# A change to a kernel

A Trainium2 kernel in raw Bass. Each change is traced through the code before it is run; then its result is given, and at the end why.

## The inputs

From the reference program:

~~~python
kernel_name = 'mk_lm_tower_d1_tok_ids256_r4_1782e4'
~~~

The reference program's inputs, by name, type and shape:

~~~text
x: int32 [64, 200]
L0_tok_item_emb: float32 [50001, 64]
L0_tok_pos_emb: float32 [200, 64]
L0_tok_ln0_w: float32 [64]
L0_tok_ln0_b: float32 [64]
L0_tok_cw: float32 [2, 101, 64, 2]
L0_tok_fln_w: float32 [2, 64]
L0_tok_fln_b: float32 [2, 64]
L0_tok_d1_w: float32 [2, 64, 256]
L0_tok_d1_b: float32 [2, 256]
L0_tok_d2_w: float32 [2, 256, 64]
L0_tok_d2_b: float32 [2, 64]
L0_tok_iln_w: float32 [2, 64]
L0_tok_iln_b: float32 [2, 64]
L0_attn_Wq: float32 [64, 512]
L0_attn_Wk: float32 [64, 512]
L0_attn_Wv: float32 [64, 512]
L0_attn_Wo: float32 [512, 64]
L0_ffn_Wr: float32 [64, 8]
L0_ffn_br: float32 [8]
L0_ffn_ln_g: float32 [8, 64]
L0_ffn_ln_b: float32 [8, 64]
L0_ffn_W1: float32 [8, 64, 256]
L0_ffn_b1: float32 [8, 256]
L0_ffn_W2: float32 [8, 256, 64]
L0_ffn_b2: float32 [8, 64]
~~~

## The kernel

This version passes the check below. Parts that the changes do not touch are left out, as marked.

~~~python
from contextlib import ExitStack
import concourse.bass as bass
from concourse import mybir
F32 = mybir.dt.float32
F16 = mybir.dt.float16
I32 = mybir.dt.int32
ALU = mybir.AluOpType
ACT = mybir.ActivationFunctionType
AX_X = mybir.AxisListType.X
RMAX = bass.bass_isa.ReduceOp.max
BATCH = 64
SEQ = 200
HID = 64
DFF = 256
HEADS = 8
# ... lines 16 to 20 left out
TILES = 2 * BATCH
GT = 8
GROUPS = TILES // GT
NC = GT // 2 * S
PT_ = 4
PAIRS = BATCH // 2
AHEAD = 2
# ... lines 28 to 34 left out
def need(eng, sem, value):
    if not (isinstance(value, int) and value <= 0):
        eng.wait_ge(sem, value)
def late(g):
    return not isinstance(g, int) or g >= 2
def first(g):
    return isinstance(g, int) and g == 0
def pipelined(eng, count, unroll, stages):
# ... lines 43 to 48 left out
    def one(step, phase):
        for stage, k in stages:
            if isinstance(step, int) and not 0 <= step - k < count:
                continue
            stage(step - k, (phase - k) % unroll)
    for step in range(start):
        one(step, step % unroll)
# ... lines 56 to 60 left out
    for step in range(start + rounds * unroll, count + lag):
        one(step, step % unroll)
def build(nc, x, emb, pos, ln0_w, ln0_b, cw, fln_w, fln_b, d1_w, d1_b, d2_w, d2_b, iln_w, iln_b,
# ... lines 64 to 67 left out
    def sem(name):
        if name not in names:
            names[name] = ctx.enter_context(nc.semaphore(name))
        return names[name]
# ... lines 72 to 76 left out
    with ctx:
# ... lines 78 to 91 left out
        AS = sb(ctx, "AS", [P, HEADS, HID], F16)
        BS = sb(ctx, "BS", [P, HEADS, HID], F16)
# ... lines 94 to 103 left out
        with ExitStack() as st:
# ... lines 105 to 113 left out
            WX = sb(st, "WX", [HID, 3, HEADS * HID])
            WXT = sb(st, "WXT", [HID, 3, HEADS, 2, HID])
            WO = sb(st, "WO", [HID, HEADS, HID])
            AN = sb(st, "AN", [P, HEADS, HID])
            BN = sb(st, "BN", [P, HEADS, HID])
# ... lines 119 to 126 left out
            TP = pb(st, "TP", [HID, 3, HEADS, HID])
            AP_ = pb(st, "AP_", [P, HEADS, HID])
            BP_ = pb(st, "BP_", [P, HEADS, HID])
# ... lines 130 to 137 left out
            def _(sp):
                small = sem("small_loads")
                n = 0
                with nc.allow_non_contiguous_dma(reason="small parameters"):
                    sp.dma_start(IDX[:], x.rearrange("b (u s) -> s (b u)", u=2)).then_inc(sem("ids_loaded"), 16)
                    todo = [
# ... lines 144 to 152 left out
                        (WO[:], wo.rearrange("(m h) d -> m h d", h=HEADS)),
# ... lines 154 to 193 left out
            def _(pool):
# ... lines 195 to 202 left out
                for g in range(GROUPS):
                    pool.wait_ge(sem(f"gathered{g}"), 16 * GT)
            @block.scalar
            def _(act):
# ... lines 207 to 210 left out
                for g in range(GROUPS):
# ... lines 212 to 214 left out
            def _(pe):
# ... lines 216 to 220 left out
                for i in range(3):
                    for h in range(HEADS):
                        last = nc.tensor.transpose(TP[:, i, h, :], WX[:, i, h::HEADS], EYE[0:HID, 0:HID])
                last.then_inc(sem("wx_transposed"), 1)
                pe.wait_ge(sem("wxt_ready"), 6)
                for h in range(HEADS):
                    last = nc.tensor.matmul(AP_[:, h, :], WXT[:, 0, h, :, :], WXT[:, 1, h, 0, :], start=True, stop=True)
                last.then_inc(sem("a_done"), 1)
                for h in range(HEADS):
# ... lines 230 to 237 left out
            def _(dve):
# ... lines 239 to 247 left out
                for l in range(LAYERS):
                    dve.wait_ge(sem("kernel_summed"), l + 1)
                    link(nc.vector.tensor_copy(KERN[:, l, :], KP[:, l, 0:LAGS]))
                    link(nc.vector.tensor_scalar(KERN[:, l, S - 1:S], KERN[:, l, S - 1:S], 1.0, None, ALU.add))
                    nc.vector.tensor_scalar(KERN[:, l, :], KERN[:, l, :], GAIN[:, l:l + 1], None,
                                            ALU.mult).then_inc(sem("kernel_ready"), 1)
                    link(nc.vector.tensor_scalar(CBIAS[:, l, :], CW0[:, l, :, 0], 1.0, None, ALU.add))
# ... lines 255 to 258 left out
                nc.vector.tensor_tensor(B1S[:], B1S[:], B1P[:], ALU.add)
# ... lines 260 to 283 left out
                def centre(g, b):
# ... lines 285 to 287 left out
                    nc.vector.tensor_tensor(xv, xv, POS[:].unsqueeze(1).broadcast_to([S, GT // 2, 2, HID]),
                                            ALU.add).then_inc(sem("pos_added"), 1)
# ... lines 290 to 292 left out
                    nc.vector.scalar_tensor_tensor(CEN[b][:], SUM[b][:].unsqueeze(2).broadcast_to([S, GT, HID]),
                                                   -1.0 / HID, xg, ALU.mult, ALU.add).then_inc(sem("n_cen"), 1)
                def scale(g, b):
# ... lines 296 to 303 left out
                    link(v.tensor_scalar(SS[:], SS[:], EPS_TOK, None, ALU.add))
                    link(v.tensor_scalar(RS[:].bitcast(I32), SS[:].bitcast(I32), -0.5, float(0x5F3759DF), ALU.mult, ALU.add))
                    for _ in range(4):
                        link(v.tensor_tensor(RT[:], RS[:], RS[:], ALU.mult))
                        link(v.scalar_tensor_tensor(RT[:], RT[:], -0.5, SS[:], ALU.mult, ALU.mult))
                        link(v.scalar_tensor_tensor(RS[:], RT[:], 1.5, RS[:], ALU.add, ALU.mult))
                    v.tensor_tensor(X[0:S, g * GT:(g + 1) * GT, :], CEN[b][:],
                                    RS[:].unsqueeze(2).broadcast_to([S, GT, HID]), ALU.mult)
                for g in range(GROUPS + 1):
                    if g < GROUPS:
# ... lines 314 to 317 left out
        for l in range(LAYERS):
            with ExitStack() as lay:
                with ExitStack() as st:
# ... lines 321 to 326 left out
                    def _(sp):
                        def load(g, b):
                            need(sp, sem("conv_mm"), cb + g - NT + 1 if not isinstance(g, int) or g >= NT else 0)
# ... lines 330 to 351 left out
                    def _(dve):
                        def store(g, b):
                            dve.wait_ge(sem("conv_mm"), cb + g + 1)
                            nc.vector.tensor_tensor(
                                Z[0:S, :, g * CH:(g + 1) * CH].rearrange("s t c -> s c t"), YP[b][:],
                                CBIAS[:, l, g * CH:(g + 1) * CH].unsqueeze(2).broadcast_to([S, CH, TILES]),
                                ALU.add).then_inc(sem("conv_out"), 1)
                        for g in range(CSTEPS):
                            store(g, g % NT)
                with ExitStack() as st:
# ... lines 362 to 375 left out
                    gb = l * GROUPS
                    last_layer = l == LAYERS - 1
                    count = AHEAD if last_layer else GROUPS
                    @block.vector
                    def _(dve):
                        def centre(k, src, g, b):
                            nc.vector.reduce_sum(SUM[b][:, k, :], src, AX_X).then_inc(sem(f"f_sum{k}"), 1)
                            dve.wait_ge(sem(f"f_sum{k}"), gb + g + 1)
                            nc.vector.scalar_tensor_tensor(
                                CEN[b][:, k], SUM[b][:, k, :].unsqueeze(2).broadcast_to([S, GT, HID]),
                                -1.0 / HID, src, ALU.mult, ALU.add).then_inc(sem(f"f_cen{k}"), 1)
# ... lines 387 to 397 left out
                        def residual(g, b):
# ... lines 399 to 402 left out
                            nc.vector.scalar_tensor_tensor(R[b][:], PY[b][:, 0:NC], D2B[:, l:l + 1], XT[b][:], ALU.add,
                                                           ALU.add).then_inc(sem("f_r"), 1)
# ... lines 405 to 407 left out
                        def scale_out(g, b):
# ... lines 409 to 417 left out
                            nc.vector.tensor_tensor(xg, HB[b][:], LASTB[:].unsqueeze(1).broadcast_to([S, GT, HID]),
                                                    ALU.add)
# ... lines 420 to 424 left out
                    def _(act):
                        def square(k, g, b):
                            act.wait_ge(sem(f"f_cen{k}"), gb + g + 1)
                            nc.scalar.activation(SQ[b][:, k], CEN[b][:, k], ACT.Square, scale=HID ** -0.5).then_inc(sem(f"f_sq{k}"), 1)
                        def affine(g, b):
                            act.wait_ge(sem("f_xt"), gb + g + 1)
                            if late(g):
                                act.wait_ge(sem("f_r"), gb + g - 1)
                            nc.scalar.activation(XT[b][:], PT[:, 0:NC], ACT.Identity, bias=FB[:, l:l + 1],
                                                 scale=FW[:, l:l + 1]).then_inc(sem("f_xt_sb"), 1)
# ... lines 435 to 442 left out
                        pipelined(act, count, 2, [(lambda g, b: square(0, g, b), 0), (affine, 1),
                                                   (gelu, 1), (lambda g, b: square(1, g, b), 2)])
                    @block.gpsimd
                    def _(pool):
                        def rstd(k, g, b):
                            pool.wait_ge(sem(f"f_ss{k}"), gb + g + 1)
                            nc.gpsimd.tensor_tensor(RS[b][:, k, :], SS[b][:, k, :], EPS_T[0:S, :], ALU.add).then_inc(sem(f"f_var{k}"), 1)
                            pool.wait_ge(sem(f"f_var{k}"), gb + g + 1)
                            nc.gpsimd.tensor_tensor(RS[b][:, k, :], RS[b][:, k, :], NHALF[0:S, 0:GT],
                                                    ALU.pow).then_inc(sem(f"f_rs{k}"), 1)
                        pipelined(pool, count, 2, [(lambda g, b: rstd(0, g, b), 0), (lambda g, b: rstd(1, g, b), 2)])
                    @block.tensor
                    def _(pe):
                        def transpose_in(g, b):
                            pe.wait_ge(sem("f_norm0"), gb + g + 1)
                            if not first(g):
# ... lines 459 to 463 left out
                        def up(g, b):
                            pe.wait_ge(sem("f_xt_sb"), gb + g + 1)
                            for i in range(4):
                                par, c = divmod(i, 2)
                                if not first(g):
# ... lines 469 to 480 left out
                        def transpose_out(g, b):
                            pe.wait_ge(sem("f_r"), gb + g + 1)
                            if not first(g):
                                pe.wait_ge(sem("f_cen1"), gb + g)
                            for p in range(GT // 2):
                                last = nc.tensor.transpose(PR[:, 2 * p:2 * p + 2, :], R[b][:, p * S:(p + 1) * S],
                                                           EYE[:])
                            last.then_inc(sem("f_rt"), 1)
                        pipelined(pe, count, 2, [(transpose_in, 1), (transpose_out, 2), (up, 1), (down, 1)])
        with ExitStack() as st:
            def two(name, shape, dt=F32):
                return [sb(st, f"{name}_{i}", shape, dt) for i in range(2)]
            SUM, SS, RS = two("a_SUM", [S, PT_]), two("a_SS", [S, PT_]), two("a_RS", [S, PT_])
            CEN, SQ, XN = two("a_CEN", [S, PT_, HID]), two("a_SQ", [S, PT_, HID]), two("a_XN", [S, PT_, 2, HID])
            H2, L2 = two("a_H2", [P, NC], F16), two("a_L2", [P, NC], F16)
            U = two("a_U", [S, PT_, HEADS, HID])
# ... lines 497 to 515 left out
            def exists(p):
                return not isinstance(p, int) or 0 <= p < PAIRS
            def tiles_of(p):
                return X[0:S, ds(p * PT_, PT_), :]
            def grouped(eng, begin, main):
                begin()
                main(0)
                with eng.Fori(1, GROUPS - AHEAD) as g:
                    main(g)
# ... lines 525 to 531 stand in the diff
                    nc.vector.reduce_sum(SUM[b][:], tiles_of(p), AX_X).then_inc(sem("a_sum"), 1)
                    dve.wait_ge(sem("a_sum"), p + 1)
                    nc.vector.scalar_tensor_tensor(CEN[b][:], SUM[b][:].unsqueeze(2).broadcast_to([S, PT_, HID]),
                                                   -1.0 / HID, tiles_of(p), ALU.mult, ALU.add).then_inc(sem("a_cen"), 1)
                def squares(p, b):
                    dve.wait_ge(sem("a_sq"), p + 1)
                    nc.vector.reduce_sum(SS[b][:], SQ[b][:], AX_X).then_inc(sem("a_ss"), 1)
                def scale(p, b):
                    dve.wait_ge(sem("a_rs"), p + 1)
                    if late(p):
                        dve.wait_ge(sem("a_xt"), p - 1)
                    nc.vector.tensor_tensor(XN[b][:], CEN[b][:].unsqueeze(2).broadcast_to([S, PT_, 2, HID]),
                                            RS[b][:].unsqueeze(2).unsqueeze(3).broadcast_to([S, PT_, 2, HID]),
                                            ALU.mult).then_inc(sem("a_norm"), 1)
                def low(p, b):
                    dve.wait_ge(sem("a_h2"), 2 * p + 2)
                    nc.vector.tensor_tensor(L2[b][:], PT[:, 0:NC], H2[b][:], ALU.subtract).then_inc(sem("a_l2"), 1)
                def values(p, b, i):
                    dve.wait_ge(sem("a_u"), p * PT_ + i + 1)
                    nc.vector.tensor_copy(U[b][:, i, :, :].rearrange("s h d -> s (h d)"),
                                          PU[0:S, :]).then_inc(sem("a_u_sb"), 1)
                def query_low(n, h):
                    own, other = slice((h % 2) * HID, (h % 2 + 1) * HID), slice((1 - h % 2) * HID, (2 - h % 2) * HID)
                    ts = TS[h // 2 % 2]
                    dve.wait_ge(sem("a_tcast"), n + 1)
                    nc.vector.tensor_tensor(ts[other, h % 2, :], PTT[own, 0:NC], ts[own, h % 2, :],
                                            ALU.subtract).then_inc(sem("a_tlow"), 1)
                def feed_forward(g, k):
                    v = nc.vector
# ... lines 561 to 568 stand in the diff
                        v.reduce_sum(fSUM[:, i, :], src, AX_X).then_inc(sem(f"x_sum{i}"), 1)
# ... lines 570 to 586 stand in the diff
                def constant(p, b):
                    dve.wait_ge(sem("a_c"), p + 1)
                    nc.vector.tensor_scalar(CB[b][:], PU[:, 2 * P:2 * P + 1], SC[:, 1:2], None, ALU.mult).then_inc(sem("a_cb"), 1)
                def add(p):
                    dve.wait_ge(sem("a_ot"), p + 1)
                    xv = tiles_of(p).rearrange("s (b u) d -> s u b d", u=2)
                    nc.vector.tensor_tensor(xv, xv, PU[0:S, 0:2 * P].rearrange("s (u b d) -> s u b d", u=2, b=2),
                                            ALU.add).then_inc(sem("a_added"), 1)
                def begin():
                    centre(0, 0)
                    squares(0, 0)
                    scale(0, 0)
                    low(0, 0)
                    for i in range(PT_):
                        values(0, 0, i)
                    query_low(0, 0)
                    query_low(1, 1)
                def main(g):
                    for b in range(2):
                        p = 2 * g + b
# ... lines 607 to 620 stand in the diff
                                        dve.wait_ge(sem("x_b"), g)
# ... lines 622 to 633 stand in the diff
            def _(pool):
                def rstd(p, b):
                    pool.wait_ge(sem("a_ss"), p + 1)
                    nc.gpsimd.tensor_tensor(RS[b][:], SS[b][:], EPS_L[0:S, 0:PT_], ALU.add).then_inc(sem("a_var"), 1)
                    pool.wait_ge(sem("a_var"), p + 1)
                    nc.gpsimd.tensor_tensor(RS[b][:], RS[b][:], NHALF[0:S, 0:PT_], ALU.pow).then_inc(sem("a_rs"), 1)
                def feed_forward(g, i):
                    pool.wait_ge(sem(f"x_ss{i}"), g + 1)
                    nc.gpsimd.tensor_tensor(fRS[:, i, :], fSS[:, i, :], EPS_T[0:S, :], ALU.add).then_inc(sem(f"x_var{i}"), 1)
                    pool.wait_ge(sem(f"x_var{i}"), g + 1)
                    nc.gpsimd.tensor_tensor(fRS[:, i, :], fRS[:, i, :], NHALF[0:S, :], ALU.pow).then_inc(sem(f"x_rs{i}"), 1)
                def affine(g):
                    pool.wait_ge(sem("x_norm1"), g + 1)
                    nc.gpsimd.tensor_tensor(fHB[:], fHB[:], LASTW[:].unsqueeze(1).broadcast_to([S, GT, HID]),
                                            ALU.mult).then_inc(sem("x_w"), 1)
                    pool.wait_ge(sem("x_w"), g + 1)
                    nc.gpsimd.tensor_tensor(X[0:S, ds((g + AHEAD) * GT, GT), :], fHB[:],
# ... lines 651 to 663 stand in the diff
                def square(p, b):
                    act.wait_ge(sem("a_cen"), p + 1)
                    nc.scalar.activation(SQ[b][:], CEN[b][:], ACT.Square, scale=HID ** -0.5).then_inc(sem("a_sq"), 1)
                def high(p, b):
                    act.wait_ge(sem("a_xt"), p + 1)
                    for bb in range(2):
                        cols = slice(bb * SEQ, (bb + 1) * SEQ)
                        nc.scalar.activation(H2[b][:, cols], PT[:, cols], ACT.Identity,
                                             accum_out=XS[b][:, bb:bb + 1]).then_inc(sem("a_h2"), 1)
                def query_high(pair, h):
                    own = slice((h % 2) * HID, (h % 2 + 1) * HID)
# ... lines 675 to 690 stand in the diff
                def tanh(n, k):
                    act.wait_ge(sem("a_s"), n + 1)
                    if late(n):
                        act.wait_ge(sem("a_av"), n - 1)
                    nc.scalar.activation(AT[k][:], PS[k][0:S, :, 0:NC], ACT.Tanh,
                                         scale=SC[0:S, 0:1]).then_inc(sem("a_tanh"), 1)
                def relu(p, b):
                    act.wait_ge(sem("a_av"), (p + 1) * HEADS)
                    if late(p):
                        act.wait_ge(sem("a_ot"), p - 1)
                    act.wait_ge(sem("a_cb"), p + 1)
                    nc.scalar.activation(RO[b][:], PO[:, 0:SEQ], ACT.Relu, bias=CB[b][:], scale=SC[:, 1:2]).then_inc(sem("a_relu"), 1)
                def begin():
                    square(0, 0)
                    high(0, 0)
                    query_high(0, 0)
                    query_high(0, 1)
                def main(g):
                    for b in range(2):
                        p = 2 * g + b
# ... lines 711 to 730 stand in the diff
            def _(pe):
                def transpose_in(p, b):
                    pe.wait_ge(sem("a_norm"), p + 1)
                    if not first(p):
                        pe.wait_ge(sem("a_u_sb"), p * PT_)
                    for i in range(PT_):
                        last = nc.tensor.transpose(PT[:, i * S:(i + 1) * S],
                                                   XN[b][:, i, :, :], EYE[0:S, 0:S])
                    last.then_inc(sem("a_xt"), 1)
                def values(p, b, i):
                    pe.wait_ge(sem("a_l2"), p + 1)
                    if not (isinstance(p, int) and p == 0 and i == 0):
                        pe.wait_ge(sem("a_u_sb"), p * PT_ + i)
                    cols = slice(i * S, (i + 1) * S)
                    nc.tensor.matmul(PU[0:S, :], H2[b][:, cols], BS[:], start=True, stop=False)
                    nc.tensor.matmul(PU[0:S, :], L2[b][:, cols], BS[:], start=False, stop=True).then_inc(sem("a_u"), 1)
                def query(pair, b, h):
                    if not first(pair):
                        pe.wait_ge(sem("a_tlow"), 2 * pair)
                    w = AS[:, h:h + 2, :]
# ... lines 751 to 779 stand in the diff
                        last.then_inc(sem("x_rt"), 1)
                def scores(n, b, h):
                    pe.wait_ge(sem("a_tlow"), n + 1)
                    if late(n):
                        pe.wait_ge(sem("a_tanh"), n - 1)
                    for bb in range(2):
                        for jc in range(2):
                            cols = slice((2 * bb + jc) * S, (2 * bb + jc + 1) * S)
                            o = PS[h % 2][0:S, bb, jc * SEQ:(jc + 1) * SEQ]
                            q = TS[h // 2 % 2][:, h % 2, bb * SEQ:(bb + 1) * SEQ]
                            nc.tensor.matmul(o, H2[b][:, cols], q, start=True, stop=False)
# ... lines 791 to 798 stand in the diff
                    last.then_inc(sem("a_c"), 1)
                def mix(n, b, h):
                    pe.wait_ge(sem("a_tanh"), n + 1)
                    for jc in range(2):
                        for bb in range(2):
                            last = nc.tensor.matmul(PO[bb * HID:(bb + 1) * HID, 0:SEQ], U[b][:, 2 * bb + jc, h, :],
                                                    AT[h % 2][:, bb, jc * SEQ:(jc + 1) * SEQ],
                                                    start=(h == 0 and jc == 0), stop=(h == HEADS - 1 and jc == 1))
                    last.then_inc(sem("a_av"), 1)
                def transpose_out(p, b):
                    pe.wait_ge(sem("a_relu"), p + 1)
                    for u in range(2):
                        last = nc.tensor.transpose(PU[0:S, u * P:(u + 1) * P], RO[b][:, u * S:(u + 1) * S], EYE[:])
                    last.then_inc(sem("a_ot"), 1)
                def begin():
                    transpose_in(0, 0)
                    for i in range(PT_):
                        values(0, 0, i)
                    query(0, 0, 0)
                def main(g):
                    for b in range(2):
                        p = 2 * g + b
                        nxt, nb = p + 1, 1 - b
                        for h in range(HEADS):
                            n = p * HEADS + h
                            if h % 2 == 0:
                                pair = p * (HEADS // 2) + h // 2 + 1
                                if h < HEADS - 2:
                                    query(pair, b, h + 2)
# ... lines 828 to 855 stand in the diff
        zs.close()
        with ExitStack() as st:
            def two(name, shape, dt=F32):
                return [sb(st, f"{name}_{i}", shape, dt) for i in range(2)]
            SUM, SS, RS, RV, VR = (two(f"m_{n}", [S, GT]) for n in ("SUM", "SS", "RS", "RV", "VR"))
            CEN, SQ, XN = two("m_CEN", [S, GT, HID]), two("m_SQ", [S, GT, HID]), two("m_XN", [S, GT, 2, HID])
            H2, L2 = two("m_H2", [P, 2, NC], F16), two("m_L2", [P, 2, NC], F16)
            LOG, EQ, OH1, OH2 = (sb(st, f"m_{n}", [S, GT, EXPERTS]) for n in ("LOG", "EQ", "OH1", "OH2"))
# ... lines 864 to 884 left out
            def exists(g):
                return not isinstance(g, int) or 0 <= g < GROUPS
            @block.sync
            def _(sp):
                for g in range(GROUPS):
                    sp.wait_ge(sem("m_out"), g + 1)
                    sp.dma_start(out_v[:, g * GT:(g + 1) * GT, :], OUT[g % 2][:]).then_inc(sem(f"m_stored{g % 2}"), 16)
                for b in range(2):
                    sp.wait_ge(sem(f"m_stored{b}"), 16 * (GROUPS // 2))
            NR = 20
            @block.vector
            def _(dve):
# ... lines 897 to 903 left out
                def centre(g, b):
                    nc.vector.reduce_sum(SUM[b][:], tiles_of(g), AX_X).then_inc(sem("m_sum"), 1)
                    dve.wait_ge(sem("m_sum"), g + 1)
                    nc.vector.scalar_tensor_tensor(CEN[b][:], SUM[b][:].unsqueeze(2).broadcast_to([S, GT, HID]),
                                                   -1.0 / HID, tiles_of(g), ALU.mult, ALU.add).then_inc(sem("m_cen"), 1)
# ... lines 909 to 916 left out
                def low(g, b):
                    for i in range(2):
                        dve.wait_ge(sem("m_h2"), 2 * g + i + 1)
                        nc.vector.tensor_tensor(L2[b][:, i, :], PT[i][:, 0:NC], H2[b][:, i, :],
                                                ALU.subtract).then_inc(sem("m_l2"), 1)
                def route(g, b, part):
                    step = [NR * g + (0, 7, 13)[part]]
                    def link(ins):
                        ins.then_inc(sem("m_route"), 1)
                        step[0] = step[0] + 1
                        dve.wait_ge(sem("m_route"), step[0])
# ... lines 928 to 931 left out
                    if part == 0:
# ... lines 933 to 936 left out
                        link(v.tensor_tensor(LOG[:], LOG[:], BR[:].unsqueeze(1).broadcast_to([S, GT, EXPERTS]), ALU.add))
# ... lines 938 to 942 left out
                    elif part == 1:
                        link(v.scalar_tensor_tensor(LOG[:], OH1[:], -1e38, LOG[:], ALU.mult, ALU.add))
# ... lines 945 to 950 left out
                    else:
                        dve.wait_ge(sem("m_exp"), g + 1)
                        link(v.tensor_scalar(WA[:], EX[:], 1.0, None, ALU.add))
# ... lines 954 to 957 left out
                        link(v.tensor_tensor(WG[:], OH1[:], OH2[:], ALU.add))
                        if not first(g):
# ... lines 960 to 963 left out
                def weigh(n, e):
# ... lines 965 to 970 left out
                    nc.vector.scalar_tensor_tensor(YW[e % 2][:], PY[:, 0:NC], B2S[:, e:e + 1], WBS[e % 2][:],
                                                   ALU.add, ALU.mult).then_inc(sem("m_yw"), 1)
                def finish(g, b):
                    dve.wait_ge(sem("m_ot"), g + 1)
                    if late(g):
                        if isinstance(g, int):
# ... lines 977 to 979 left out
                    nc.vector.tensor_tensor(OUT[b][:].rearrange("s (k p) d -> s p k d", k=2),
                                            tiles_of(g).rearrange("s (k p) d -> s p k d", k=2),
                                            PT[0][0:S, :].rearrange("s (p k d) -> s p k d", p=GT // 2, k=2),
                                            ALU.add).then_inc(sem("m_out"), 1)
                def begin(g, b):
                    if first(g):
# ... lines 986 to 988 left out
                        low(0, 0)
# ... lines 990 to 992 left out
                def main(g, b):
                    nxt, nb = g + 1, 1 - b
                    for e in range(EXPERTS):
                        n = g * EXPERTS + e
                        if e == 3 and exists(g - 1):
                            finish(g - 1, nb)
                        if exists(nxt):
                            if e == 0:
                                centre(nxt, nb)
                            if e == 1:
                                squares(nxt, nb)
                            if e == 4:
                                scale(nxt, nb)
                            if e == 5:
                                low(nxt, nb)
                        if e > 0:
                            weigh(n - 1, e - 1)
                        elif exists(g - 1):
                            weigh(n - 1, EXPERTS - 1)
                        if exists(nxt) and e >= 5:
                            route(nxt, nb, e - 5)
                pipelined(dve, GROUPS, 2, [(begin, 0), (main, 1)])
                weigh(GROUPS * EXPERTS - 1, EXPERTS - 1)
                finish(GROUPS - 1, (GROUPS - 1) % 2)
            @block.gpsimd
            def _(pool):
                pool.wait_ge(sem("m_init"), 4)
                def rstd(g, b):
                    step = [3 * g]
                    def link(ins):
                        ins.then_inc(sem("m_stat"), 1)
                        step[0] = step[0] + 1
                        pool.wait_ge(sem("m_stat"), step[0])
                    q = nc.gpsimd
                    pool.wait_ge(sem("m_ss"), g + 1)
                    link(q.tensor_tensor(RV[b][:], SS[b][:], EPS_L[0:S, :], ALU.add))
                    link(q.tensor_tensor(VR[b][:], RV[b][:], EPS_L[0:S, :], ALU.mult))
                    link(q.tensor_tensor(VR[b][:], VR[b][:], SS[b][:], ALU.add))
                    q.tensor_tensor(RS[b][:], VR[b][:], NHALF[0:S, 0:GT], ALU.pow).then_inc(sem("m_rs"), 1)
                def logit_scale(g, b):
                    step = [3 * g]
                    def link(ins):
                        ins.then_inc(sem("m_stat2"), 1)
                        step[0] = step[0] + 1
                        pool.wait_ge(sem("m_stat2"), step[0])
# ... lines 1038 to 1046 left out
                def accumulate(n, e, b):
                    pool.wait_ge(sem("m_yw"), n + 1)
                    if e == 0:
                        nc.gpsimd.tensor_tensor(ACC[b][:], YW[0][:], ZERO[:], ALU.add).then_inc(sem("m_acc"), 1)
                    else:
                        pool.wait_ge(sem("m_acc"), n)
                        nc.gpsimd.tensor_tensor(ACC[b][:], ACC[b][:], YW[e % 2][:], ALU.add).then_inc(sem("m_acc"), 1)
                def begin(g, b):
                    if first(g):
                        rstd(0, 0)
                        logit_scale(0, 0)
                        exponent(0, 0)
                def main(g, b):
                    nxt, nb = g + 1, 1 - b
                    for e in range(EXPERTS):
                        n = g * EXPERTS + e
                        if exists(nxt):
                            if e == 2:
                                rstd(nxt, nb)
                            if e == 3:
                                logit_scale(nxt, nb)
                            if e == 7:
                                exponent(nxt, nb)
                        if e > 0:
                            accumulate(n - 1, e - 1, b)
                        elif exists(g - 1):
                            accumulate(n - 1, EXPERTS - 1, nb)
                pipelined(pool, GROUPS, 2, [(begin, 0), (main, 1)])
                accumulate(GROUPS * EXPERTS - 1, EXPERTS - 1, (GROUPS - 1) % 2)
            @block.scalar
            def _(act):
                def square(g, b):
                    act.wait_ge(sem("m_cen"), g + 1)
                    nc.scalar.activation(SQ[b][:], CEN[b][:], ACT.Square, scale=HID ** -0.5).then_inc(sem("m_sq"), 1)
                def high(g, b):
                    act.wait_ge(sem("m_xt"), g + 1)
                    for i in range(2):
                        nc.scalar.copy(H2[b][:, i, :], PT[i][:, 0:NC]).then_inc(sem("m_h2"), 1)
# ... lines 1085 to 1095 left out
                def begin(g, b):
                    if first(g):
                        square(0, 0)
                        high(0, 0)
                        weights(0, 0)
                def main(g, b):
                    nxt, nb = g + 1, 1 - b
                    for e in range(EXPERTS):
                        gelu(g * EXPERTS + e, e)
                        if exists(nxt):
                            if e == 0:
                                square(nxt, nb)
                            if e == 4:
                                high(nxt, nb)
                        if e == 0 and not first(g):
                            weights(g, b)
                pipelined(act, GROUPS, 2, [(begin, 0), (main, 1)])
            @block.tensor
            def _(pe):
                pe.wait_ge(sem("m_init"), 4)
                def transpose_in(g, b):
                    pe.wait_ge(sem("m_norm"), g + 1)
                    if not first(g):
                        pe.wait_ge(sem("m_wt"), g)
                    if not isinstance(g, int) or g >= 2:
# ... lines 1121 to 1138 left out
                def up(n, e, b, i):
                    k, c = divmod(i, 2)
                    if not first(n):
# ... lines 1142 to 1145 left out
                def down(n, e, b, group):
                    if not first(n):
# ... lines 1148 to 1161 left out
                def transpose_out(g, b):
                    pe.wait_ge(sem("m_acc"), EXPERTS * (g + 1))
                    for p in range(GT // 2):
                        last = nc.tensor.transpose(PT[0][0:S, p * P:(p + 1) * P], ACC[b][:, p * S:(p + 1) * S], EYE[:])
                    last.then_inc(sem("m_ot"), 1)
                def begin(g, b):
                    if first(g):
# ... lines 1169 to 1172 left out
                def main(g, b):
                    nxt, nb = g + 1, 1 - b
                    for e in range(EXPERTS):
# ... lines 1176 to 1180 left out
                        elif exists(g - 1):
                            down(n - 1, EXPERTS - 1, nb, g - 1)
                        if e == 0 and not first(g):
                            transpose_weights(g, b)
                        if e == 2 and exists(g - 1):
                            transpose_out(g - 1, nb)
                        if exists(nxt):
                            if e == 4:
                                transpose_in(nxt, nb)
                            if e == 5:
                                logits(nxt, nb)
                pipelined(pe, GROUPS, 2, [(begin, 0), (main, 1)])
                down(GROUPS * EXPERTS - 1, EXPERTS - 1, (GROUPS - 1) % 2, GROUPS - 1)
                transpose_out(GROUPS - 1, (GROUPS - 1) % 2)
# ... lines 1195 to 1230 left out
~~~

## The check

Each version is built for the chip and then run in the instruction-level simulator with its race detector on. The run must end, and the outputs must be finite and agree with the reference within bounds. A version can fail by a data race, a semaphore race, a deadlock, NaN or inf, wrong values, a read of memory that it has not written, or a refusal by the build. The simulator fills memory that was never written with NaN and refuses most reads of bytes that still belong to an earlier tile.

## Change 1, to the kernel above

~~~diff
--- before.py
+++ after.py
@@ -525,7 +525,12 @@
                 for g in range(GROUPS - AHEAD, GROUPS):
                     main(g)
             def fed(g):
-                return not isinstance(g, int) or g + AHEAD < GROUPS
+                return not isinstance(g, int) or 0 <= g < GROUPS - AHEAD
+            def along(step, g, k):
+                if fed(g):
+                    step(g, k)
+                if fed(g - 1):
+                    step(g - 1, 2 * HEADS + k)
             @block.vector
             def _(dve):
                 def centre(p, b):
@@ -561,8 +566,8 @@
                     zg = Z[0:S, ds((g + AHEAD) * GT, GT), :]
                     def wide(t):
                         return t.unsqueeze(2).broadcast_to([S, GT, HID])
-                    if k in (1, 13):
-                        i = k // 13
+                    if k in (2, 15):
+                        i = k // 15
                         src = (zg, PFR)[i]
                         if i:
                             dve.wait_ge(sem("x_rt"), g + 1)
@@ -570,17 +575,17 @@
                         dve.wait_ge(sem(f"x_sum{i}"), g + 1)
                         v.scalar_tensor_tensor(fCEN[:, i], wide(fSUM[:, i, :]), -1.0 / HID, src, ALU.mult,
                                                ALU.add).then_inc(sem(f"x_cen{i}"), 1)
-                    if k in (2, 14):
-                        i = k // 14
+                    if k in (4, 17):
+                        i = k // 17
                         dve.wait_ge(sem(f"x_sq{i}"), g + 1)
                         v.reduce_sum(fSS[:, i, :], fSQ[:, i], AX_X).then_inc(sem(f"x_ss{i}"), 1)
-                    if k in (5, 15):
-                        i = k // 15
+                    if k in (6, 20):
+                        i = k // 20
                         if i and not first(g):
                             dve.wait_ge(sem("x_b"), g)
                         dve.wait_ge(sem(f"x_rs{i}"), g + 1)
                         v.tensor_tensor((fXN, fHB)[i][:], fCEN[:, i], wide(fRS[:, i, :]), ALU.mult).then_inc(sem(f"x_norm{i}"), 1)
-                    if k == 11:
+                    if k == 13:
                         dve.wait_ge(sem("x_y"), g + 1)
                         v.scalar_tensor_tensor(fR[:], PF[:, 0:NC], D2B[:, L1:L1 + 1], fXT[:], ALU.add,
                                                ALU.add).then_inc(sem("x_r"), 1)
@@ -607,14 +612,6 @@
                         nxt, nb = p + 1, 1 - b
                         for h in range(HEADS):
                             n = p * HEADS + h
-                            if h == 4 and exists(nxt):
-                                low(nxt, nb)
-                            if h < HEADS - 2 or exists(nxt):
-                                query_low(n + 2, (h + 2) % HEADS)
-                            if h == 3:
-                                constant(p, b)
-                            if h == 3 and exists(p - 1):
-                                add(p - 1)
                             if exists(nxt):
                                 if h == 0:
                                     if b and not first(g):
@@ -622,12 +619,21 @@
                                     centre(nxt, nb)
                                 if h == 2:
                                     squares(nxt, nb)
-                                if h == 3:
+                                if h == 5:
+                                    low(nxt, nb)
+                            if h < HEADS - 2 or exists(nxt):
+                                query_low(n + 2, (h + 2) % HEADS)
+                            if h == 3:
+                                constant(p, b)
+                                if exists(p - 1):
+                                    add(p - 1)
+                                if exists(nxt):
                                     scale(nxt, nb)
-                                if h >= 4:
-                                    values(nxt, nb, h - 4)
-                            if fed(g):
-                                feed_forward(g, b * HEADS + h)
+                            if h == 0 and not first(p):
+                                values(p, b, PT_ - 1)
+                            if h >= 5 and exists(nxt):
+                                values(nxt, nb, h - 5)
+                            along(feed_forward, g, b * HEADS + h)
                 grouped(dve, begin, main)
                 add(PAIRS - 1)
             @block.gpsimd
@@ -651,13 +657,15 @@
                                             LASTB[:].unsqueeze(1).broadcast_to([S, GT, HID]),
                                             ALU.add).then_inc(sem("x_b"), 1)
                 def main(g):
-                    for b in range(2):
-                        if exists(2 * g + b + 1):
-                            rstd(2 * g + b + 1, 1 - b)
-                        if fed(g):
-                            feed_forward(g, b)
+                    if fed(g - 1):
+                        feed_forward(g - 1, 1)
+                    rstd(2 * g + 1, 1)
                     if fed(g):
-                        affine(g)
+                        feed_forward(g, 0)
+                    if fed(g - 1):
+                        affine(g - 1)
+                    if exists(2 * g + 2):
+                        rstd(2 * g + 2, 0)
                 grouped(pool, lambda: rstd(0, 0), main)
             @block.scalar
             def _(act):
@@ -675,16 +683,16 @@
                     act.wait_ge(sem("a_t"), pair + 1)
                     nc.scalar.copy(TS[h // 2 % 2][own, h % 2, :], PTT[own, 0:NC]).then_inc(sem("a_tcast"), 1)
                 def feed_forward(g, k):
-                    if k in (1, 13):
-                        i = k // 13
+                    if k in (3, 16):
+                        i = k // 16
                         act.wait_ge(sem(f"x_cen{i}"), g + 1)
                         nc.scalar.activation(fSQ[:, i], fCEN[:, i], ACT.Square, scale=HID ** -0.5).then_inc(sem(f"x_sq{i}"), 1)
-                    if k == 6:
+                    if k == 7:
                         act.wait_ge(sem("x_xt"), g + 1)
                         nc.scalar.activation(fXT[:], PF[:, 0:NC], ACT.Identity, bias=FB[:, L1:L1 + 1],
                                              scale=FW[:, L1:L1 + 1]).then_inc(sem("x_xt_sb"), 1)
-                    if 7 <= k <= 10:
-                        i = k - 7
+                    if 8 <= k <= 11:
+                        i = k - 8
                         act.wait_ge(sem("x_h"), 4 * g + i + 1)
                         nc.scalar.activation(fG[:, i, :], PF[:, 0:NC], ACT.Gelu,
                                              bias=D1B[:, L1, i % 2:i % 2 + 1]).then_inc(sem("x_g"), 1)
@@ -711,20 +719,17 @@
                         nxt, nb = p + 1, 1 - b
                         for h in range(HEADS):
                             n = p * HEADS + h
-                            k = b * HEADS + h
-                            if h == 4 and exists(nxt):
-                                high(nxt, nb)
                             if h < HEADS - 2 or exists(nxt):
                                 query_high(p * (HEADS // 2) + h // 2 + 1, (h + 2) % HEADS)
-                            if fed(g) and 6 <= k <= 10:
-                                feed_forward(g, k)
                             tanh(n, h % 2)
                             if h == 0 and exists(p - 1):
                                 relu(p - 1, nb)
-                            if h == 1 and exists(nxt):
-                                square(nxt, nb)
-                            if fed(g) and k in (1, 13):
-                                feed_forward(g, k)
+                            if exists(nxt):
+                                if h == 1:
+                                    square(nxt, nb)
+                                if h == 4:
+                                    high(nxt, nb)
+                            along(feed_forward, g, b * HEADS + h)
                 grouped(act, begin, main)
                 relu(PAIRS - 1, (PAIRS - 1) % 2)
             @block.tensor
@@ -751,29 +756,29 @@
                     nc.tensor.matmul(PTT[:, 0:NC], w, H2[b][:], start=True, stop=False)
                     nc.tensor.matmul(PTT[:, 0:NC], w, L2[b][:], start=False, stop=True).then_inc(sem("a_t"), 1)
                 def feed_forward(g, k):
-                    if k == 5:
+                    if k == 7:
                         pe.wait_ge(sem("x_norm0"), g + 1)
                         if not first(g):
                             pe.wait_ge(sem("x_cen1"), g)
                         for p in range(GT // 2):
                             last = nc.tensor.transpose(PF[:, p * S:(p + 1) * S], fXN[:, 2 * p:2 * p + 2, :], EYE[0:S, 0:S])
                         last.then_inc(sem("x_xt"), 1)
-                    if 6 <= k <= 9:
-                        i = k - 6
+                    if 8 <= k <= 11:
+                        i = k - 8
                         if i == 0:
                             pe.wait_ge(sem("x_xt_sb"), g + 1)
                         else:
                             pe.wait_ge(sem("x_g"), 4 * g + i)
                         nc.tensor.matmul(PF[:, 0:NC], D1Z[:, L1, i // 2, i % 2 * P:(i % 2 + 1) * P], fXT[:],
                                          start=True, stop=True).then_inc(sem("x_h"), 1)
-                    if k == 10:
+                    if k == 12:
                         pe.wait_ge(sem("x_g"), 4 * g + 4)
                         for c in range(2):
                             for par in range(2):
                                 last = nc.tensor.matmul(PF[par * HID:(par + 1) * HID, 0:NC], D2[:, L1, c, :],
                                                         fG[:, 2 * par + c, :], start=(c == 0), stop=(c == 1))
                         last.then_inc(sem("x_y"), 1)
-                    if k == 11:
+                    if k == 14:
                         pe.wait_ge(sem("x_r"), g + 1)
                         for p in range(GT // 2):
                             last = nc.tensor.transpose(PFR[:, 2 * p:2 * p + 2, :], fR[:, p * S:(p + 1) * S], EYE[:])
@@ -791,8 +796,6 @@
                             last = nc.tensor.matmul(o, L2[b][:, cols], q, start=False, stop=True)
                     last.then_inc(sem("a_s"), 1)
                 def constant(p, b):
-                    if first(p):
-                        pe.wait_ge(sem("a_u_sb"), PT_)
                     for bb in range(2):
                         last = nc.tensor.matmul(PU[bb * HID:(bb + 1) * HID, 2 * P:2 * P + 1], BSUM[:], XS[b][:, bb:bb + 1],
                                                 start=True, stop=True)
@@ -828,28 +831,30 @@
                                 elif exists(nxt):
                                     query(pair, nb, 0)
                             scores(n, b, h)
-                            if h > 0:
-                                if h == 1 and exists(p - 1):
-                                    pe.wait_ge(sem("a_relu"), p)
-                                if h == 1:
-                                    pe.wait_ge(sem("a_u_sb"), (p + 1) * PT_)
-                                mix(n - 1, b, h - 1)
-                            elif exists(p - 1):
-                                mix(n - 1, nb, HEADS - 1)
-                            if h == 2 and exists(p - 1):
-                                transpose_out(p - 1, nb)
+                            if h == 0:
+                                if exists(p - 1):
+                                    mix(n - 1, nb, HEADS - 1)
+                                if not first(p):
+                                    values(p, b, PT_ - 1)
                             if h == 2:
+                                if exists(p - 1):
+                                    transpose_out(p - 1, nb)
                                 constant(p, b)
                             if exists(nxt):
-                                if h == 3:
+                                if h == 4:
                                     pe.wait_ge(sem("a_cb"), p + 1)
                                     if exists(p - 1):
                                         pe.wait_ge(sem("a_added"), p)
                                     transpose_in(nxt, nb)
-                                if h >= 4:
-                                    values(nxt, nb, h - 4)
-                            if fed(g):
-                                feed_forward(g, b * HEADS + h)
+                                if h >= 5:
+                                    values(nxt, nb, h - 5)
+                            along(feed_forward, g, b * HEADS + h)
+                            if h > 0:
+                                if h == 1:
+                                    pe.wait_ge(sem("a_u_sb"), (p + 1) * PT_)
+                                    if exists(p - 1):
+                                        pe.wait_ge(sem("a_relu"), p)
+                                mix(n - 1, b, h - 1)
                 grouped(pe, begin, main)
                 mix(PAIRS * HEADS - 1, (PAIRS - 1) % 2, HEADS - 1)
                 transpose_out(PAIRS - 1, (PAIRS - 1) % 2)
~~~

### Trace

1. Hunks, in diff order.
 - `fed` now accepts `0 <= g < GROUPS - AHEAD`. A new `along` runs step k for group g and step 16+k for group g-1.
 - DVE `feed_forward`: k 1/13 becomes 2/15, 2/14 becomes 4/17, 5/15 becomes 6/20, 11 becomes 13 (fSUM, fCEN, fSS, fXN, fHB, fR).
 - DVE `main`: `low` goes to h 5, `values(nxt)` to h 5..7, and the fourth `values` to h 0 of the next pair (PT, PU, U, L2).
 - Pool `main`: `affine` and the second rstd of group g-1 now run inside main(g).
 - ACT: squares at k 3/16, affine at 7, Gelu at 8..11. `high` follows `tanh` at h 4.
 - PE: k 7, 8..11, 12, 14. The `a_u_sb` wait leaves `constant`, `transpose_in` goes to h 4, and for h > 0 `mix(n-1)` goes to the end of the step.

2. Trip coverage. GROUPS is 16, so the trips are main(0), a loop over 1..13, then main(14) and main(15). In main(0), `fed(-1)` is False, so only group 0's k 0..15 run. Loop trip 1 runs group 1's k 0..15 and group 0's k 16..31. main(14) has `fed(14)` False and `fed(13)` True, which finishes group 13. main(15) runs neither. Each of groups 0..13 gets every k once, and the four engines share the predicate.

3. Does a symbolic g-1 break a `first` guard? DVE k 20 waits `x_b >= g'`. On trip 1 g' is 0, but `first` is False for a non-integer, so the wait is for 0 and is met at once. Nothing is owed then, because no earlier `affine` has read fHB. The slice `ds((g + AHEAD) * GT, GT)` with g-1 stays within groups 2..15.

4. Does X arrive in time? Pair nxt = 2g+2 lies in group g+1, written by `affine(g-1)`, whose `x_b` count is g. DVE `centre` at b=1, h=0 (step 8) waits `x_b >= g`. `affine(g-1)` needs `x_norm1 >= g`, which DVE k 20 gives at step 4 of the same trip, before step 8. At g=0, nxt=2 is in group 1, finished earlier. At g=14 the wait for 14 is met by `affine(13)`. The later wait therefore cannot stall.

5. Pool order against DVE. Pool does `feed_forward(g-1, 1)` (needs DVE k 17, step 1), `rstd(2g+1, 1)` (needs `squares` at step 2), `feed_forward(g, 0)` (k 4, step 4), `affine(g-1)` (k 20, step 4) and `rstd(2g+2, 0)` (step 10). DVE consumes at step 3 (`scale`), step 4 (k 20, needs `x_rs1`), step 6 (k 6, needs `x_rs0`) and step 11. At step 4, `along` issues k 4 before k 20, and k 20 needs only Pool's first item. No cycle appears. `exists(32)` drops the final rstd.

6. Feed-forward chain. DVE k 2 → ACT 3 → DVE 4 → Pool → DVE 6 → PE 7 → ACT 7 → PE 8. ACT 7 waits `x_xt`, and PE issues k 7 before `mix` of that step. Its preceding `tanh(7)` needs mix(5), issued at the end of step 6. PE 8..11 and ACT 8..11 alternate by `x_h` and `x_g`. PE 12 needs ACT 11, DVE 13 needs PE 12, PE 14 needs DVE 13, DVE 15 needs PE 14, and ACT 16 and DVE 17 follow. Every link goes to a later step, or to a point in the same step reached first.

7. Do PF and PFR survive the longer span? The allocation lines are left out, so sharing one bank is possible. PE k 7 waits `x_cen1 >= g`, which follows both DVE reads of PFR for group g-1. k 17 and k 20 read only SBUF. fCEN[:,1] is rewritten at step 15, after k 20 of step 4. PE k 14 waits `x_r`, so DVE has finished with PF.

8. PT and PU may also share a bank, since `transpose_in` waits on `a_u_sb`. At h 4 PE waits `a_cb >= p+1`, `a_added >= p`, `a_norm` and `a_u_sb >= 4*nxt`: every earlier PU reader, `add(p-1)` included, is finished. `values(nxt, 0)` waits `a_l2`, so PT has been read by `low`, which itself waited for both `high` increments.

9. The split `values`. For pair p, items 0..2 run at h 5..7 of p-1 and item 3 at h 0 of p, on both PE and DVE, with counts 4p+1..4p+4. PE item 3 waits `a_u_sb >= 4p+3`, given by DVE at h 7 of p-1. For p=0 `begin` does all four and `not first(p)` skips the duplicate. For p=1 the integer test is True. For p=31 item 3 still runs, since its guard is not `exists(nxt)`.

10. Is the wait removed from `constant` covered? `constant(0)` at h 2 writes PU column 256. At h 1 PE runs `pe.wait_ge(sem("a_u_sb"), (p + 1) * PT_)`, now at the step's end but still ahead of h 2, and for every p. It also guards `transpose_out(p-1)` and U for `mix` of head 0.

11. U overwrite. DVE `values(nxt)` writes U[nb], last read by `mix(p-1, head 7)` at PE h 0 of p. The `a_u` it waits for comes from a later matmul, and the Trainium skill's TensorE page says MATMULs complete in program order. That closes it.

12. `query` at h 6 reads H2[nb] and L2[nb] waiting only on `a_tlow`. PE passed `a_l2 >= nxt+1` in `values(nxt, 0)` at h 5. H2[nb] is rewritten by `high` only after `a_xt`, behind all scores of p-1.

13. Moved `mix`. `tanh(n)` waits `a_av >= n-1`, which is mix(n-2), issued in step n-1. `scores(n)` needs tanh(n-2). `mix(n-1)` needs `tanh(n-1)`, whose inputs are earlier. At h 0 ACT runs `relu(p-1)` after `tanh`, needing mix of head 7, which PE issues at h 0. PE then waits `a_relu >= p` at h 1, before the start=True write of PO. The count after the loop is unchanged.

14. Main attention steps for a cycle. DVE h 3 needs `a_c` and `a_ot` from PE h 2. PE h 4 needs DVE h 3. ACT `high` at h 4 needs PE h 4. DVE `low` at h 5 needs ACT h 4, and PE h 5 needs `low`. DVE h 4 `query_low(6)` needs ACT `query_high`, which precedes `high`, and PE's query, which waits only for lows through head 5 (DVE h 3). No cycle.

15. Tail. For p=31 the `a_added` wait is skipped. `transpose_out(31)` writes PU after `scores` of head 6 waited on `a_tlow`, an increment that follows `add(30)` in DVE's FIFO (`query_low` at h 4). `constant(31)` is covered through `a_cb` and `a_relu`.

16. Weighing. No new operand or buffer appears. The riskiest new access is the late write of X by `affine(g-1)` against `centre(2g+2)`, closed by `dve.wait_ge(sem("x_b"), g)`. Next is the fourth `values`, closed by the wait for `(p + 1) * PT_` at h 1. What stays uncertain is the omitted bank allocation. The forecast is a pass.

Verdict before the run: it passes the check (chance of passing: 87 in 100).

### Result

The version passed the check.

## Why change 1 passed

A near version deadlocked:

~~~text
DeadlockException: Deadlock detected!
simulate(): machine quiescent with 12 timeline(s) still parked — deadlock:
  Core 0: DVE waits for PL, PL waits for DVE.
  The program has branches, so an instruction said to be still to come may never run.
  Core 0: DVE is stuck at I-2736 (EventSemaphore, just before kernel.py:548): a_rs (Sem169) is 3 and must be >= 4. PL I-3052 (TensorTensor, kernel.py:645) would add 1, but comes 6 instructions after I-3037, where PL is stuck; 4 more instructions would add to it.
[cut]
~~~

From that version to this one:

~~~diff
--- before.py
+++ after.py
@@ -658,11 +658,13 @@
                                             ALU.add).then_inc(sem("x_b"), 1)
                 def main(g):
-                    for b in range(2):
-                        if exists(2 * g + b + 1):
-                            rstd(2 * g + b + 1, 1 - b)
-                        if fed(g):
-                            feed_forward(g, b)
+                    if fed(g - 1):
+                        feed_forward(g - 1, 1)
+                    rstd(2 * g + 1, 1)
                     if fed(g):
-                        affine(g)
+                        feed_forward(g, 0)
+                    if fed(g - 1):
+                        affine(g - 1)
+                    if exists(2 * g + 2):
+                        rstd(2 * g + 2, 0)
                 grouped(pool, lambda: rstd(0, 0), main)
             @block.scalar
~~~

It could most easily have broken in the Pool queue. `feed_forward(g - 1, 1)` and `affine(g - 1)` now get their inputs in DVE's trip g: `x_ss1` at step 1 (k 17), `x_norm1` at step 4 (k 20). Between them, at step 3, DVE runs `scale(2g+1)`, which waits `a_rs >= 2g+2`. Pool must therefore issue `rstd(2g + 1, 1)` before the wait on `x_norm1` that this trip answers. The new `main` does so: `rstd(2g + 1, 1)` stands ahead of `affine(g - 1)`.

The near version kept the old Pool loop. After `rstd(2g + b + 1, 1 - b)` had run for pairs 1 and 2, `a_rs` stood at 3 with the one from the start. `feed_forward(0, 1)` could pass on k 17 of DVE trip 1. `affine(0)` then waited `x_norm1 >= 1`, which DVE gives at step 4. DVE was held at step 3 by `scale(3)`, and `rstd(3)` came behind `affine(0)`. The message matches: `a_rs` "is 3 and must be >= 4", DVE waiting for PL and PL for DVE, with the missing add later in Pool's queue than I-3037. That I-3037 is the `x_norm1` wait is likely; the printed part does not name its semaphore.

The rule comes from the code and the message: an engine cannot reach an increment that stands behind its own blocked wait.

On a chip. No chip run of this version is shown, and a pass in the simulator leaves that open.

The trace in hindsight. The forecast was right. Step 5 decided it: it lists the Pool order, with `rstd(2g+1, 1)` ahead of `affine(g-1)`, and matches it to DVE steps 1, 2, 3 and 4. Step 4 adds the `x_b` side: `affine(g-1)` brings the count to g, and `x_norm1` comes at step 4, before the wait at step 8. Step 16 ranks the late X write first, although the tightest place is `scale` at step 3, which step 5 had closed. Steps 7 and 8 touched left-out allocation lines; the pass settles the doubt about shared banks in the simulator only.

To carry over. When a change delays one engine's stages into the next loop trip, lay the consumer engine's queue beside the producer's step by step. Check that no wait for a delayed result stands ahead of an increment the producer needs before giving that result.
